# A change to a kernel

A Trainium2 kernel in Tile for eight cores. Each change is traced through the code before it is run; then its result is given, and at the end why.

## The kernel

This version passes the check below.

~~~python
import concourse.bass as bass
from concourse import mybir
F32 = mybir.dt.float32
BF = mybir.dt.bfloat16
FH = mybir.dt.float16
U32 = mybir.dt.uint32
I32 = mybir.dt.int32
ALU = mybir.AluOpType
AF = mybir.ActivationFunctionType
AX = mybir.AxisListType
C8 = ("core_a", "core_b", "hbm")
GROUPS = [list(range(8))]
BIG = 1.0e16
CAP = 384
NCH = CAP // 128
WIN = 208
LOS = (0, 48)
FORCE_DENSE = False
def input_shard_spec():
    return {"x": (C8, None), "adj": (C8, None)}
class K:
    pass
def kernel(tc, ins, outs):
    nc = tc.nc
    with (
        tc.sbuf_pool(name="cst", bufs=1) as cst,
        tc.sbuf_pool(name="wk", bufs=2) as wk,
        tc.sbuf_pool(name="wk4", bufs=4) as wk4,
        tc.tile_pool(name="ps", bufs=8, space=bass.MemoryType.PSUM) as psp,
        tc.tile_pool(name="dr", bufs=1, space=bass.MemoryType.DRAM) as dr,
    ):
        body(tc, nc, ins, outs[0], cst, wk, wk4, psp, dr)
def body(tc, nc, ins, out, cst, wk, wk4, psp, dr):
    v, s, t, g, sp = nc.vector, nc.scalar, nc.tensor, nc.gpsimd, nc.sync
    def psf():
        return psp.tile([128, 512], F32, name="psf", tag="ps")
    def psb():
        return psp.tile([128, 1024], BF, name="psb", tag="ps")
    def mm(o, l, r, first, last):
        t.matmul(o, l, r, start=first, stop=last)
    def T(name, shape, dt=BF, tag=None):
        return cst.tile(shape, dt, name=name, tag=tag or name)
    def cp(eng, o, i):
        if eng is s:
            s.copy(o, i)
        else:
            eng.tensor_copy(o, i)
    ET_ = mybir.EngineType
    plan = []
    def at(when, fn):
        plan.append((when, len(plan), fn))
    def run_plan():
        todo = sorted(plan, key=lambda e: (e[0], e[1]))
        plan.clear()
        with tc.manual_schedule(engines={ET_.PE, ET_.Activation, ET_.DVE}):
            for _, _, fn in todo:
                fn()
    s.preload_act_table_set("natural_log_exp_and_others")
    x0 = T("x0", [128, 2, 256])
    sp.dma_start(out=x0[:], in_=ins["x"][:, :].rearrange("(a p) c -> p a c", p=128))
    adj = T("adj", [128, 2, 2048])
    for a in range(2):
        for hf in range(2):
            sp.dma_start(
                out=adj[:, a, hf * 1024 : hf * 1024 + 1024],
                in_=ins["adj"][a * 128 : a * 128 + 128, hf * 1024 : hf * 1024 + 1024],
            )
    def load(name, shape, src, dt=BF, eng=sp):
        w = T(name, shape, dt)
        eng.dma_start(out=w[:], in_=src)
        return w
    nw = load("nw", [128, 2], ins["L0_gnn_node_w"][:, :].rearrange("(c p) o -> p (c o)", p=128))
    E = load("E", [128, 2, 256], ins["L0_gnn_edge_w"][:, :].rearrange("(c p) e -> p c e", p=128))
    fc1 = T("fc1", [128, 4, 2, 256])
    for e in range(0, 4, 2):
        sp.dma_start(out=fc1[:, e : e + 2, :, :], in_=ins["L0_ffn_fc1_w"][e : e + 2, :, :].rearrange("e (c p) i -> p e c i", p=128))
    g0b = load("g0b", [1, 256], ins["L0_gnn_bias"][:].unsqueeze(0))
    gt5 = T("gt5", [5, 256])
    sp.dma_start(out=gt5[0:4, :], in_=ins["L0_ffn_gate_w"][:, :])
    sp.dma_start(out=gt5[4:5, :], in_=ins["L0_ffn_thr_w"][:, :])
    W0 = load("W0", [128, 2, 256], ins["L0_gnn_weight"][:, :].rearrange("(c p) e -> p c e", p=128))
    fc2 = T("fc2", [128, 4, 2, 256])
    for e in range(0, 4, 2):
        sp.dma_start(out=fc2[:, e : e + 2, :, :], in_=ins["L0_ffn_fc2_w"][e : e + 2, :, :].rearrange("e (c p) o -> p e c o", p=128))
    lA = T("lA", [128, 2, 4, 32])
    lB = T("lB", [128, 256])
    v.memset(lA[:], 0.0)
    v.memset(lB[:], 0.0)
    for c in range(2):
        sp.dma_start(
            out=lA[:, c, :, 0:16],
            in_=ins["L0_ffn_lora_A"][:, c * 128 : c * 128 + 128, :].rearrange("e p r -> p e r"),
        )
    for e in range(4):
        sp.dma_start(out=lB[e * 32 : e * 32 + 16, :], in_=ins["L0_ffn_lora_B"][e, :, :])
    mx8 = load("mx8", [8, 256], ins["L1_ffn_mixer_w"][:, :])
    mxb = load("mxb", [1, 8], ins["L1_ffn_mixer_b"][:].unsqueeze(0))
    eb = load("eb", [8, 256], ins["L1_ffn_expert_biases"][:, :])
    Wk = T("Wk", [128, 2, 8, 64])
    Wv = T("Wv", [128, 2, 8, 64])
    Wq = T("Wq", [128, 2, 8, 64])
    Wo = T("Wo", [128, 4, 256])
    ew = T("ew", [128, 8, 2, 256])
    def l1_loads():
        v.memset(Wk[0:1, 0, 0, 0:1], 0.0)
        for w_, nm in ((Wk, "L1_gnn_Wks"), (Wv, "L1_gnn_Wvs")):
            for c in range(2):
                sp.dma_start(out=w_[:, c, :, :], in_=ins[nm][:, c * 128 : c * 128 + 128, :].rearrange("h p k -> p h k"))
        sp.dma_start(out=Wo[:], in_=ins["L1_gnn_Wo"][:, :, :].rearrange("(u w) k o -> (w k) u o", w=2))
        for c in range(2):
            sp.dma_start(out=Wq[:, c, :, :], in_=ins["L1_gnn_Wqs"][:, c * 128 : c * 128 + 128, :].rearrange("h p k -> p h k"))
        for k in range(0, 8, 2):
            sp.dma_start(out=ew[:, k : k + 2, :, :], in_=ins["L1_ffn_expert_weights"][k : k + 2, :, :].rearrange("e (c p) i -> p e c i", p=128))
    at(29.3, l1_loads)
    onesf = T("onesf", [128, 128], F32)
    onesb = T("onesb", [1, 128])
    epsc = T("epsc", [128, 1], F32)
    code = T("code", [128, 2048], FH)
    v.memset(onesf[:], 1.0)
    v.memset(epsc[:], 1e-5)
    v.memset(onesb[:], 1.0)
    identf = T("identf", [128, 128], F32)
    ident = T("ident", [128, 128])
    for q in range(4):
        g.iota(code[:, q * 512 : q * 512 + 512], pattern=[[1, 512]], base=1 + q * 512, channel_multiplier=0, allow_small_or_imprecise_dtypes=True)
        if q == 0:
            g.affine_select(identf[:], onesf[:], pattern=[[1, 128]], compare_op=ALU.is_equal, fill=0.0, base=0, channel_multiplier=-1)
    tri = T("tri", [128, 128], FH)
    nones = T("nones", [128, 32], F32)
    gc = T("gc", [128, 4], F32)
    halfm = T("halfm", [128, 2], FH)
    skc = T("skc", [128, NCH, 16], F32)
    ob64 = T("ob64", [128, 128], FH)
    dup = T("dup", [128, 4, 4, 32], FH)
    Pz = [[T(f"Pz{w}{i}", [128, 256]) for i in range(3)] for w in range(2)]
    v.memset(tri[:], 0.0)
    v.memset(nones[:], -1.0)
    v.memset(halfm[:], 0.0)
    v.memset(halfm[0:64, 0:1], 1.0)
    v.memset(halfm[64:128, 1:2], 1.0)
    for j in range(4):
        b = slice(j * 32, j * 32 + 32)
        for i, val in enumerate(((0.0, 0.0, WIN + 0.5, -1.0e6), (384.0, 128.0, 1.0e6, LOS[1] - 0.5))[j % 2]):
            v.memset(gc[b, i : i + 1], val)
    v.memset(ob64[:], 0.0)
    for j in range(2):
        v.memset(ob64[j * 64 : j * 64 + 64, j * 64 : j * 64 + 64], 1.0)
    for w in range(2):
        for i in range(3):
            if w == 0:
                v.memset(Pz[w][i][:, WIN:256], 0.0)
            else:
                v.memset(Pz[w][i][:, 0 : LOS[1]], 0.0)
    def consts1():
        for j in range(4):
            b = slice(j * 32, j * 32 + 32)
            g.affine_select(
                tri[b, b], (nones if j % 2 else onesf)[b, 0:32], pattern=[[1, 32]],
                compare_op=ALU.is_ge if j % 2 else ALU.is_gt, fill=0.0, base=0, channel_multiplier=-1,
            )
        g.iota(skc[:], pattern=[[-128, NCH], [1, 16]], base=0, channel_multiplier=-1, allow_small_or_imprecise_dtypes=True)
    ln = {}
    def ln_stats(key, xt, aa):
        for a in aa:
            st = T(f"st{key}{a}", [128, 6], F32)
            v.bn_stats(out=st[:], in_=xt[:, a, :])
            ln[key, a] = st
    def ln_stats2(key, aa):
        for a in aa:
            mv = T(f"mv{key}{a}", [128, 2], F32)
            v.bn_aggr(out=mv[:], in_=ln[key, a][:])
            rs = T(f"rs{key}{a}", [128, 1], F32)
            s.activation(rs[:], mv[:, 1:2], AF.Ln, bias=epsc[:])
            s.activation(rs[:], rs[:], AF.Exp, scale=-0.5)
            ln[key, a] = (mv, rs)
    def ln_apply(key, xt, xn, aa):
        for a in aa:
            mv, rs = ln[key, a]
            v.tensor_scalar(
                out=xn[:, a, :], in0=xt[:, a, :], scalar1=mv[:, 0:1], scalar2=rs[:],
                op0=ALU.subtract, op1=ALU.mult,
            )
    def rowsT(xn, xT, aa, eng):
        p = psb()
        n = len(aa) * 128
        for c in range(2):
            for i, a in enumerate(aa):
                o = c * n + i * 128
                t.transpose(p[:, o : o + 128], xn[:, a, c * 128 : c * 128 + 128], ident[:])
        cp(eng, xT[:, :, aa[0] * 128 : aa[0] * 128 + n], p[:, 0 : 2 * n].rearrange("p (c r) -> p c r", c=2))
    def wpiece(w_flat, srcs, b, eng, scale=None):
        p = psb()
        for i, sr in enumerate(srcs):
            t.transpose(p[:, i * 128 : i * 128 + 128], sr, ident[:])
        o = w_flat[:, b * 128 : (b + len(srcs)) * 128]
        if scale is not None and eng is s:
            s.mul(o, p[:, 0 : len(srcs) * 128], scale)
        elif scale is not None:
            v.tensor_scalar(out=o, in0=p[:, 0 : len(srcs) * 128], scalar1=scale, scalar2=None, op0=ALU.mult)
        else:
            cp(eng, o, p[:, 0 : len(srcs) * 128])
    def wt_at(when, step, name, srcs, outshape, engs=(s,), scale=None):
        w = T(name, outshape)
        axes = " ".join(f"x{i}" for i in range(len(outshape) - 1))
        flat = w[:].rearrange(f"p {axes} -> p ({axes})")
        for n, b in enumerate(range(0, len(srcs), 4)):
            at(when + n * step, lambda b=b, n=n: wpiece(flat, srcs[b : b + 4], b, engs[n % len(engs)], scale))
        return w
    xn0 = T("xn0", [128, 2, 256])
    xnT0 = T("xnT0", [128, 2, 256])
    lg = T("lg", [128, 2], F32)
    def ident_():
        v.tensor_copy(ident[:], identf[:])
    at(9.5, ident_)
    at(11.0, lambda: ln_stats(0, x0, (0, 1)))
    at(11.5, lambda: ln_stats2(0, (0, 1)))
    at(12.7, lambda: ln_apply(0, x0, xn0, (0, 1)))
    at(14.2, lambda: rowsT(xn0, xnT0, (0, 1), s))
    def logits():
        plg = psf()
        for a in range(2):
            for c in range(2):
                mm(plg[:, a : a + 1], xnT0[:, c, a * 128 : a * 128 + 128], nw[:, c : c + 1], c == 0, c == 1)
        s.copy(lg[:], plg[:, 0:2])
    at(15.0, logits)
    ag0 = dr.tile([2048, 256], BF, name="ag0")
    lgall = T("lgall", [128, 8, 2], F32)
    cand = T("cand", [128, 2, 32], FH)
    cand2 = T("cand2", [128, 2, 32], FH)
    J = T("J", [128, 2, 17], FH)
    rowsum = T("rowsum", [128, 2], F32)
    junk = T("junk", [128, 2048])
    deg = T("deg", [128, 2], F32)
    degh = T("degh", [128, 2], FH)
    off = T("off", [128, 2], F32)
    off1 = T("off1", [128, 2], F32)
    end = T("end", [128, 2], F32)
    vals = T("vals", [128, 2, 4, 512], FH, tag="UT1")
    R = T("R", [128, 2, CAP], FH)
    slot1 = code[:, 0:CAP]
    idx = [T(f"idx{a}", [128, NCH, 2], U32) for a in range(2)]
    def seg_mul(a, q, eng):
        sl = slice(q * 512, q * 512 + 512)
        eng.tensor_tensor(out=vals[:, a, q, :], in0=adj[:, a, sl], in1=code[:, sl], op=ALU.mult)
    def seg_max(a, q):
        v.max(out=cand[:, a, q * 8 : q * 8 + 8], in_=vals[:, a, q, :])
    def top16(a):
        v.max(out=J[:, a, 0:8], in_=cand[:, a, :])
        v.match_replace(out=cand2[:, a, :], in_to_replace=J[:, a, 0:8], in_values=cand[:, a, :], imm_value=0.0)
        v.max(out=J[:, a, 8:16], in_=cand2[:, a, :])
        has = wk.tile([128, 16], F32, name="has")
        v.tensor_scalar(out=has[:], in0=J[:, a, 0:16], scalar1=0.5, scalar2=0.0, op0=ALU.is_gt, op1=ALU.add, accum_out=deg[:, a : a + 1])
        v.tensor_copy(degh[:, a : a + 1], deg[:, a : a + 1])
    Jp = [T(f"Jp{a}", [128, 2, 17], FH) for a in range(2)]
    def slots(a):
        poff = psf()
        mm(poff[:, 0:1], tri[:], degh[:, a : a + 1], True, True)
        v.tensor_scalar(out=off[:, a : a + 1], in0=poff[:, 0:1], scalar1=gc[:, 0:1], scalar2=None, op0=ALU.add)
        v.tensor_scalar(out=off1[:, a : a + 1], in0=off[:, a : a + 1], scalar1=1.0, scalar2=None, op0=ALU.add)
        v.tensor_add(end[:, a : a + 1], off[:, a : a + 1], deg[:, a : a + 1])
        v.tensor_copy(J[:, a, 16:17], off[:, a : a + 1])
        cl = wk.tile([128, CAP], FH, name="cl")
        v.tensor_scalar(out=cl[:], in0=slot1, scalar1=off1[:, a : a + 1], scalar2=end[:, a : a + 1], op0=ALU.max, op1=ALU.min)
        v.tensor_tensor(
            out=Jp[a][:], in0=J[:, a, :].unsqueeze(1).to_broadcast([128, 2, 17]),
            in1=halfm[:].unsqueeze(2).to_broadcast([128, 2, 17]), op=ALU.mult,
        )
        v.tensor_tensor(out=R[:, a, :], in0=cl[:], in1=slot1, op=ALU.is_equal)
    psl = {}
    def select(a):
        psel = psf()
        psl[a] = psel
        for c in range(NCH):
            mm(psel[:, c * 34 : c * 34 + 34], R[:, a, c * 128 : c * 128 + 128], Jp[a][:].rearrange("p h k -> p (h k)"), True, True)
    def indices(a):
        pv = psl[a][:, 0 : NCH * 34].rearrange("p (c h k) -> p c h k", c=NCH, h=2)
        oh = wk.tile([128, NCH, 2, 16], F32, name="oh")
        for c in range(1):
            v.tensor_tensor(
                out=oh[:], in0=skc[:].unsqueeze(2).to_broadcast([128, NCH, 2, 16]),
                in1=pv[:, :, :, 16:17].to_broadcast([128, NCH, 2, 16]), op=ALU.add,
            )
        v.scalar_tensor_tensor(out=oh[:], in0=oh[:], scalar=0.0, in1=pv[:, :, :, 0:16], op0=ALU.is_equal, op1=ALU.mult)
        codes = wk.tile([128, NCH, 2], F32, name="codes")
        v.tensor_reduce(out=codes[:], in_=oh[:], axis=AX.X, op=ALU.add)
        v.tensor_scalar(out=codes[:], in0=codes[:], scalar1=-1.0, scalar2=0.0, op0=ALU.add, op1=ALU.max)
        v.tensor_scalar(out=idx[a][:], in0=codes[:], scalar1=2047.0, scalar2=None, op0=ALU.min)
    for q in range(4):
        at(12.0 + q, lambda q=q: seg_mul(0, q, g if q == 3 else v))
        at(12.1 + q, lambda q=q: seg_max(0, q))
    at(15.05, lambda: seg_mul(1, 0, g))
    at(15.06, consts1)
    for q in range(1, 4):
        at(15.07 + q * 0.01, lambda q=q: seg_mul(1, q, g))
    at(16.0, lambda: top16(0))
    at(16.8, lambda: seg_max(1, 0))
    at(17.0, lambda: slots(0))
    at(18.5, lambda: select(0))
    at(18.6, lambda: seg_max(1, 1))
    at(18.7, lambda: indices(0))
    at(20.5, lambda: seg_max(1, 2))
    at(20.6, lambda: seg_max(1, 3))
    at(20.7, lambda: top16(1))
    at(22.0, lambda: slots(1))
    at(23.0, lambda: select(1))
    at(23.4, lambda: indices(1))
    for a in range(2):
        at(12.75 + 2.1 * a, lambda a=a: s.activation(junk[:], adj[:, a, :], AF.Copy, accum_out=rowsum[:, a : a + 1]))
    M0 = T("M0", [128, 2, 256])
    qt0 = T("qt0", [128, 2, 256])
    x0b = T("x0b", [128, 2, 256], F32)
    ET = wt_at(16.0, 1, "ET", [E[:, dc, c * 128 : c * 128 + 128] for c in range(2) for dc in range(2)], [128, 2, 256])
    def m0_():
        pm = psf()
        for dc in range(2):
            for c in range(2):
                mm(pm[:, dc * 256 : dc * 256 + 256], ET[:, c, dc * 128 : dc * 128 + 128], ET[:, c, :], c == 0, c == 1)
        s.mul(M0[:].rearrange("p c e -> p (c e)"), pm[:], -1.0)
    def qt0_():
        pq = psf()
        for ec in range(2):
            for dc in range(2):
                mm(pq[:, ec * 256 : ec * 256 + 256], M0[:, dc, ec * 128 : ec * 128 + 128], xnT0[:, dc, :], dc == 0, dc == 1)
        s.copy(qt0[:].rearrange("p c r -> p (c r)"), pq[:])
    def x0b_():
        pb = psf()
        mm(pb[:, 0:256], onesb[:], g0b[:], True, True)
        for a in range(2):
            v.tensor_tensor(out=x0b[:, a, :], in0=x0[:, a, :], in1=pb[:, 0:256], op=ALU.add)
    at(17.5, m0_)
    at(18.0, qt0_)
    at(29.1, x0b_)
    nd = {}
    na = T("na", [128, 2], F32)
    def node1():
        m1 = wk.tile([128, 1], F32, name="m1")
        v.reduce_max(out=m1[:], in_=lgall[:].rearrange("p r a -> p (r a)"), axis=AX.X)
        pt = psf()
        t.transpose(pt[0:1, 0:128], m1[:], identf[:])
        nd["pt"] = pt
    def node2():
        m2 = wk.tile([1, 1], F32, name="m2")
        v.tensor_reduce(out=m2[:], in_=nd["pt"][0:1, 0:128], axis=AX.X, op=ALU.max, negate=True)
        pt2 = psf()
        mm(pt2[:, 0:1], onesf[0:1, :], m2[:], True, True)
        nd["pt2"] = pt2
    def node3():
        nmax = wk.tile([128, 1], F32, name="nmax")
        v.tensor_copy(nmax[:], nd["pt2"][:, 0:1])
        ex = wk.tile([128, 16], F32, name="ex")
        es = wk.tile([128, 1], F32, name="es")
        s.activation(ex[:], lgall[:].rearrange("p r a -> p (r a)"), AF.Exp, bias=nmax[:], accum_out=es[:])
        s.activation(na[:], lg[:], AF.Exp, bias=nmax[:])
        pt3 = psf()
        mm(pt3[:, 0:1], onesf[:], es[:], True, True)
        nd["pt3"] = pt3
    def node4():
        rt = wk.tile([128, 1], F32, name="rt")
        v.reciprocal(rt[:], nd["pt3"][:, 0:1])
        v.tensor_scalar(out=na[:], in0=na[:], scalar1=rt[:], scalar2=None, op0=ALU.mult)
    at(27.35, node1)
    at(27.55, node2)
    at(27.9, node3)
    at(28.6, node4)
    selfc = T("selfc", [128, 2], F32)
    selfn = T("selfn", [128, 2], F32)
    spos = T("spos", [128, 2], F32)
    flag = T("flag", [128, 1], I32)
    nf = T("nf", [128, 1], F32)
    offw = T("offw", [128, 2, 3], F32)
    offwh = T("offwh", [128, 2, 3], FH)
    ck = {}
    def selfcode():
        pv = nc.vector.partition_id()
        for a in range(2):
            sj = wk.tile([128, 128], F32, name="sj")
            v.tensor_tensor_reduce(
                out=sj[:], in0=identf[:], in1=code[:, bass.ds(pv * 256 + a * 128, 128)], scale=1.0, scalar=0.0,
                op0=ALU.mult, op1=ALU.add, accum_out=selfc[:, a : a + 1],
            )
    def windows():
        v.tensor_scalar(out=offw[:, :, 0], in0=off[:], scalar1=gc[:, 1:2], scalar2=1.0, op0=ALU.subtract, op1=ALU.add)
        v.tensor_scalar(out=offw[:, :, 1], in0=end[:], scalar1=gc[:, 1:2], scalar2=None, op0=ALU.subtract)
    def rowinfo():
        for a in range(2):
            has = wk.tile([128, 16], F32, name="has2")
            v.tensor_scalar(out=has[:], in0=J[:, a, 0:16], scalar1=selfc[:, a : a + 1], scalar2=0.0, op0=ALU.is_equal, op1=ALU.add, accum_out=selfn[:, a : a + 1])
            has = wk.tile([128, 16], F32, name="has3")
            v.tensor_scalar(out=has[:], in0=J[:, a, 0:16], scalar1=selfc[:, a : a + 1], scalar2=0.0, op0=ALU.is_gt, op1=ALU.add, accum_out=spos[:, a : a + 1])
        v.tensor_add(offw[:, :, 2], offw[:, :, 0], spos[:])
        v.tensor_copy(offwh[:], offw[:])
        ptot = psf()
        mm(ptot[:, 0:2], ob64[:], degh[:], True, True)
        pd = psf()
        for j in range(4):
            mm(pd[:, j * 6 : j * 6 + 6], dup[:, j, :, :].rearrange("p w m -> p (w m)"), offwh[:].rearrange("p a k -> p (a k)"), True, True)
        ck["tot"], ck["pd"] = ptot, pd
    def complete():
        bad = wk.tile([128, 10], F32, name="bad")
        v.tensor_tensor(out=bad[:, 0:2], in0=rowsum[:], in1=deg[:], op=ALU.not_equal)
        v.tensor_scalar(out=bad[:, 2:4], in0=selfn[:], scalar1=1.0, scalar2=None, op0=ALU.not_equal)
        v.tensor_scalar(out=bad[:, 4:6], in0=offw[:, :, 1], scalar1=gc[:, 2:3], scalar2=None, op0=ALU.is_gt)
        v.tensor_scalar(out=bad[:, 6:8], in0=offw[:, :, 0], scalar1=1.0, scalar2=gc[:, 3:4], op0=ALU.subtract, op1=ALU.is_lt)
        v.tensor_scalar(out=bad[:, 8:10], in0=ck["tot"][:, 0:2], scalar1=CAP + 0.5, scalar2=None, op0=ALU.is_gt)
        nbad = wk.tile([128, 1], F32, name="nbad")
        v.tensor_reduce(out=nbad[:], in_=bad[:], axis=AX.X, op=ALU.add)
        pbad = psf()
        mm(pbad[:, 0:1], onesf[:], nbad[:], True, True)
        ck["bad"] = pbad
    def flags():
        v.tensor_scalar(out=flag[:], in0=ck["bad"][:, 0:1], scalar1=0.0, scalar2=None, op0=ALU.is_gt)
        if FORCE_DENSE:
            v.memset(flag[:], 1)
        v.tensor_scalar(out=nf[:], in0=flag[:], scalar1=-1.0, scalar2=1.0, op0=ALU.mult, op1=ALU.add)
    maskA = T("maskA", [128, 2, 256])
    maskD = [[T(f"maskD{ti}{w}", [128, WIN]) for w in range(2)] for ti in range(4)]
    dsc = T("dsc", [128, 4, 2, 3], F32)
    def mask0(a):
        cl = wk.tile([128, 256], FH, name="cl0")
        v.tensor_scalar(out=cl[:], in0=code[:, 0:256], scalar1=offw[:, a, 0:1], scalar2=offw[:, a, 1:2], op0=ALU.max, op1=ALU.min)
        ne = wk.tile([128, 256], FH, name="ne0")
        v.tensor_tensor(out=ne[:], in0=cl[:], in1=code[:, 0:256], op=ALU.not_equal)
        v.tensor_scalar(out=maskA[:, a, :], in0=ne[:], scalar1=BIG, scalar2=None, op0=ALU.mult)
    def mask1(ti, w):
        a, j = ti // 2, (ti % 2) * 2 + w
        sl = code[:, LOS[w] : LOS[w] + WIN]
        md = maskD[ti][w]
        cl = wk.tile([128, WIN], FH, name="cl1")
        g.tensor_scalar(out=cl[:], in0=sl, scalar1=dsc[:, j, a, 0:1], scalar2=dsc[:, j, a, 1:2], op0=ALU.max, op1=ALU.min)
        dd = wk.tile([128, WIN], FH, name="dd1")
        g.tensor_tensor(out=dd[:], in0=cl[:], in1=sl, op=ALU.subtract)
        g.tensor_tensor(out=dd[:], in0=dd[:], in1=dd[:], op=ALU.mult)
        eq = wk.tile([128, WIN], BF, name="eq1")
        g.tensor_scalar(out=eq[:], in0=dd[:], scalar1=0.5, scalar2=BIG, op0=ALU.is_gt, op1=ALU.mult)
        sb = wk.tile([128, WIN], BF, name="sb1")
        g.tensor_scalar(out=sb[:], in0=sl, scalar1=dsc[:, j, a, 2:3], scalar2=-0.01, op0=ALU.is_equal, op1=ALU.mult)
        g.tensor_tensor(out=md[:], in0=eq[:], in1=sb[:], op=ALU.add)
    at(22.9, selfcode)
    at(27.4, windows)
    at(27.6, lambda: mask0(0))
    at(28.0, rowinfo)
    at(28.4, complete)
    at(28.9, flags)
    at(29.2, lambda: v.tensor_copy(dsc[:].rearrange("p j a k -> p (j a k)"), ck["pd"][:, 0:24]))
    at(30.4, lambda: mask0(1))
    at(21.9, lambda: v.tensor_copy(dup[:], identf[:].rearrange("p (j m) -> p j m", j=4).unsqueeze(2).to_broadcast([128, 4, 4, 32])))
    gwT = T("gwT", [128, 2, 8])
    mwT = T("mwT", [128, 2, 8])
    BFm = T("BFm", [128, 256])
    def gates():
        p = psb()
        for c in range(2):
            t.transpose(p[:, c * 8 : c * 8 + 5], gt5[:, c * 128 : c * 128 + 128], ident[0:5, 0:5])
        s.copy(gwT[:, :, 0:5], p[:, 0:16].rearrange("p (c k) -> p c k", c=2)[:, :, 0:5])
    def mixers():
        p = psb()
        for c in range(2):
            t.transpose(p[:, c * 8 : c * 8 + 8], mx8[:, c * 128 : c * 128 + 128], ident[0:8, 0:8])
        s.copy(mwT[:].rearrange("p c k -> p (c k)"), p[:, 0:16])
    def bfm():
        pbf = psf()
        for e in range(4):
            for oc in range(2):
                mm(pbf[e * 32 : e * 32 + 32, 0:256], BT[:, oc, e * 32 : e * 32 + 32], fc2T[:, oc, e, :], oc == 0, oc == 1)
        s.copy(BFm[:], pbf[:, 0:256])
    at(19.9, gates)
    at(44.9, mixers)
    fc1T = wt_at(18.7, 0.75, "fc1T", [fc1[:, e, hc, ic * 128 : ic * 128 + 128] for e in range(4) for ic in range(2) for hc in range(2)], [128, 4, 2, 256])
    fc2T = wt_at(23.5, 0.8, "fc2T", [fc2[:, e, dc, oc * 128 : oc * 128 + 128] for oc in range(2) for e in range(4) for dc in range(2)], [128, 2, 4, 256])
    BT = wt_at(27.45, 1, "BT", [lB[:, oc * 128 : oc * 128 + 128] for oc in range(2)], [128, 2, 128])
    at(34.0, bfm)
    WkT = wt_at(38.6, 3.2, "WkT", [Wk[:, dc, 2 * u : 2 * u + 2, :].rearrange("p h k -> p (h k)") for u in range(4) for dc in range(2)], [128, 4, 256], scale=-0.125)
    WvT = wt_at(40.2, 3.2, "WvT", [Wv[:, dc, 2 * u : 2 * u + 2, :].rearrange("p h k -> p (h k)") for u in range(4) for dc in range(2)], [128, 4, 256])
    Wvo = T("Wvo", [128, 2, 8, 256])
    def wvo(h, eng):
        u, rows = h // 2, slice((h % 2) * 64, (h % 2) * 64 + 64)
        p = psf()
        for dc in range(2):
            mm(p[:, dc * 256 : dc * 256 + 256], WvT[rows, u, dc * 128 : dc * 128 + 128], Wo[rows, u, :], True, True)
        cp(eng, Wvo[:, :, h, :], p[:].rearrange("p (c o) -> p c o", c=2))
    def exchange0():
        with tc.collective(replica_groups=GROUPS, shared_outs=[ag0[:], lgall[:]], sems=2) as cc:
            r0, r1 = cc.sems
            i0 = cc.remote_dma_broadcast_einops(
                ag0[:].rearrange("(r a p) c -> r a p c", r=8, p=128), xn0[:], remote_sem=r0, repeat="R p a c -> S R a p c"
            )
            i1 = cc.remote_dma_broadcast_einops(lgall[:], lg[:], remote_sem=r1, repeat="R p a -> S p R a")
            cc.wait_inc(r0, i0, acquire=[ag0[:]])
            cc.wait_inc(r1, i1, acquire=[lgall[:]])
    def gather(name, src, a, hf, gs):
        gt = T(f"{name}{a}{hf}", [128, NCH, 256], tag=f"gat{a * 2 + hf}")
        for c in range(NCH):
            g.indirect_dma_start(
                out=gt[:, c, :], out_offset=None, in_=src,
                in_offset=bass.IndirectOffsetOnAxis(ap=idx[a][:, c, hf : hf + 1], axis=0),
            )
        gs[a * 2 + hf] = gt
    g0 = {}
    at(15.2, exchange0)
    at(20.4, lambda: [gather("ga", ag0[:], 0, hf, g0) for hf in range(2)])
    at(24.8, lambda: [gather("ga", ag0[:], 1, hf, g0) for hf in range(2)])
    run_plan()
    rv = nc.values_load(flag[0:1, 0:1], min_val=0, max_val=1)
    def dense(lvl, src, qt):
        nh = 1 if lvl == 0 else 8
        with tc.sbuf_pool(name=f"dn{lvl}", bufs=1) as dn:
            xr = dn.tile([128, 16, 256], BF, name="xr")
            sp.dma_start(out=xr[:], in_=src[:].rearrange("(j p) c -> p j c", p=128))
            xT = dn.tile([128, 2, 2048], BF, name="xT")
            for j in range(0, 16, 4):
                p = psb()
                for c in range(2):
                    for jj in range(4):
                        o = c * 512 + jj * 128
                        t.transpose(p[:, o : o + 128], xr[:, j + jj, c * 128 : c * 128 + 128], ident[:])
                for c in range(2):
                    v.tensor_copy(xT[:, c, j * 128 : j * 128 + 512], p[:, c * 512 : c * 512 + 512])
            mk = dn.tile([128, 2048], BF, name="mk")
            sm = dn.tile([128, 2048], F32, name="dsm")
            P = dn.tile([128, 2048], BF, name="dP")
            mn4 = dn.tile([128, 4], F32, name="mn4")
            mn = dn.tile([128, 1], F32, name="dmn")
            rsum = dn.tile([128, 1], F32, name="drs")
            for a in range(2):
                if lvl == 0:
                    v.tensor_scalar(out=mk[:], in0=adj[:, a, :], scalar1=0.0, scalar2=BIG, op0=ALU.is_le, op1=ALU.mult)
                else:
                    ey = dn.tile([128, 2048], BF, name="ey", tag="ep")
                    v.tensor_scalar(out=ey[:], in0=code[:], scalar1=selfc[:, a : a + 1], scalar2=None, op0=ALU.is_equal)
                    v.tensor_tensor(out=mk[:], in0=adj[:, a, :], in1=ey[:], op=ALU.max)
                    v.tensor_scalar(out=mk[:], in0=mk[:], scalar1=-BIG, scalar2=BIG, op0=ALU.mult, op1=ALU.add)
                    v.tensor_scalar(out=ey[:], in0=ey[:], scalar1=-0.01, scalar2=None, op0=ALU.mult)
                    v.tensor_tensor(out=mk[:], in0=mk[:], in1=ey[:], op=ALU.add)
                UTd = dn.tile([128, nh, 2, 128], BF, name="UTd")
                for h in range(nh):
                    lq = dn.tile([128, 2, 128], BF, name="lq")
                    for ec in range(2):
                        i = qt(a, h, ec)
                        o = lq[:, ec, :]
                        if lvl:
                            o = o.rearrange("p (w r) -> p w r", w=4)
                        v.tensor_copy(o, i)
                    for b in range(4):
                        ps = psf()
                        for ec in range(2):
                            mm(ps[:], lq[:, ec, :], xT[:, ec, b * 512 : b * 512 + 512], ec == 0, ec == 1)
                        v.tensor_tensor_reduce(
                            out=sm[:, b * 512 : b * 512 + 512], in0=ps[:], in1=mk[:, b * 512 : b * 512 + 512], scale=1.0, scalar=3.0e38,
                            op0=ALU.add, op1=ALU.min, accum_out=mn4[:, b : b + 1],
                        )
                    v.tensor_reduce(out=mn[:], in_=mn4[:], axis=AX.X, op=ALU.min)
                    s.activation(P[:], sm[:], AF.Exp, bias=mn[:], scale=-1.0, accum_out=rsum[:])
                    v.reciprocal(rsum[:], rsum[:])
                    v.tensor_scalar(out=P[:], in0=P[:], scalar1=rsum[:], scalar2=None, op0=ALU.mult)
                    if lvl == 0:
                        v.tensor_tensor(out=P[:], in0=P[:], in1=adj[:, a, :], op=ALU.mult)
                    PT = dn.tile([128, 16, 128], BF, name="dPT", tag="ep")
                    for j in range(0, 16, 8):
                        p = psb()
                        for jj in range(8):
                            t.transpose(p[:, jj * 128 : jj * 128 + 128], P[:, (j + jj) * 128 : (j + jj) * 128 + 128], ident[:])
                        s.copy(PT[:, j : j + 8, :].rearrange("p j r -> p (j r)"), p[:])
                    pu = psf()
                    for dc in range(2):
                        for j in range(16):
                            mm(pu[:, dc * 128 : dc * 128 + 128], xr[:, j, dc * 128 : dc * 128 + 128], PT[:, j, :], j == 0, j == 15)
                    v.tensor_copy(UTd[:, h, :, :], pu[:, 0:256].rearrange("p (c r) -> p c r", c=2))
                po = psf()
                for h in range(nh):
                    for dc in range(2):
                        mm(po[:, 0:256], UTd[:, h, dc, :], W0[:, dc, :] if lvl == 0 else Wvo[:, dc, h, :], h == 0 and dc == 0, h == nh - 1 and dc == 1)
                if lvl == 0:
                    v.scalar_tensor_tensor(out=x0b[:, a, :], in0=po[:, 0:256], scalar=na[:, a : a + 1], in1=x0b[:, a, :], op0=ALU.mult, op1=ALU.add)
                else:
                    v.tensor_tensor(out=x2[:, a, :], in0=x2[:, a, :], in1=po[:, 0:256], op=ALU.add)
    with tc.If(rv > 0):
        dense(0, ag0, lambda a, h, ec: qt0[:, ec, a * 128 : a * 128 + 128])
    x1 = T("x1", [128, 2, 256], F32)
    x2 = T("x2", [128, 2, 256], F32)
    xts = {}
    st = {}
    def make_xt(key, gs, ti, eng):
        p = psb()
        for c in range(NCH):
            for ec in range(2):
                o = ec * CAP + c * 128
                t.transpose(p[:, o : o + 128], gs[ti][:, c, ec * 128 : ec * 128 + 128], ident[:])
        xt = wk4.tile([128, 2, CAP], BF, name="xt")
        cp(eng, xt[:].rearrange("p c r -> p (c r)"), p[:, 0 : 2 * CAP])
        xts[key, ti] = xt
    def soft_min(key, ps, mask, n):
        sm = wk4.tile([128, 256], F32, name="sm")
        mn = wk4.tile([128, 1], F32, name="mn")
        v.tensor_tensor_reduce(out=sm[:, 0:n], in0=ps, in1=mask, scale=1.0, scalar=3.0e38, op0=ALU.add, op1=ALU.min, accum_out=mn[:])
        pe = wk4.tile([128, 256], BF, name="pe")
        rsum = wk4.tile([128, 1], F32, name="rsum")
        s.activation(pe[:, 0:n], sm[:, 0:n], AF.Exp, bias=mn[:], scale=-1.0, accum_out=rsum[:])
        st[key] = (pe, rsum)
    def soft_norm(key, out, n):
        pe, rsum = st.pop(key)
        ri = wk4.tile([128, 1], F32, name="ri")
        v.reciprocal(ri[:], rsum[:])
        v.tensor_scalar(out=out, in0=pe[:, 0:n], scalar1=ri[:], scalar2=nf[:], op0=ALU.mult, op1=ALU.mult)
    def a0_scores(a):
        ps = psf()
        for j in range(4):
            for ec in range(2):
                r = a * 128 + j * 32
                w = j % 2
                mm(ps[j * 32 : j * 32 + 32, 0:256], qt0[:, ec, r : r + 32], xts[0, a * 2 + j // 2][:, ec, w * 128 : w * 128 + 256], ec == 0, ec == 1)
        soft_min((0, a), ps[:, 0:256], maskA[:, a, :], 256)
    def a0_norm(a):
        P = wk.tile([128, 256], BF, name="P0")
        soft_norm((0, a), P[:], 256)
        st["P0", a] = P
    def a0_T(a):
        P = st.pop(("P0", a))
        p = psb()
        for c in range(2):
            t.transpose(p[:, c * 128 : c * 128 + 128], P[:, c * 128 : c * 128 + 128], ident[:])
        PT = wk.tile([128, 2, 128], BF, name="PT0")
        v.tensor_copy(PT[:].rearrange("p c r -> p (c r)"), p[:, 0:256])
        st["PT0", a] = PT
    def a0_U(a):
        PT = st.pop(("PT0", a))
        pu = psf()
        for j in range(4):
            w = j % 2
            for dc in range(2):
                o = dc * 128 + j * 32
                for c in range(2):
                    mm(pu[:, o : o + 32], g0[a * 2 + j // 2][:, w + c, dc * 128 : dc * 128 + 128], PT[:, c, j * 32 : j * 32 + 32], c == 0, c == 1)
        UT = wk.tile([128, 2, 128], BF, name="UT0")
        s.copy(UT[:].rearrange("p c r -> p (c r)"), pu[:, 0:256])
        po = psf()
        for dc in range(2):
            mm(po[:, 0:256], UT[:, dc, :], W0[:, dc, :], dc == 0, dc == 1)
        v.scalar_tensor_tensor(out=x1[:, a, :], in0=po[:, 0:256], scalar=na[:, a : a + 1], in1=x0b[:, a, :], op0=ALU.mult, op1=ALU.add)
    xn1 = T("xn1", [128, 2, 256])
    xnT1 = T("xnT1", [128, 2, 256])
    hT = T("hT", [128, 4, 2, 256], tag="fc2")
    wg = T("wg", [128, 2, 4], F32)
    def gating1(a):
        pg = psf()
        st["pg", a] = pg
        for c in range(2):
            mm(pg[:, 0:5], xnT1[:, c, a * 128 : a * 128 + 128], gwT[:, c, 0:5], c == 0, c == 1)
    def gating2(a):
        pg = st.pop(("pg", a))
        gm = wk.tile([128, 1], F32, name="gm")
        v.tensor_reduce(out=gm[:], in_=pg[:, 0:4], axis=AX.X, op=ALU.max)
        t5 = wk.tile([128, 5], F32, name="t5")
        v.tensor_scalar(out=t5[:, 4:5], in0=pg[:, 4:5], scalar1=-1.0, scalar2=None, op0=ALU.mult)
        v.tensor_scalar(out=t5[:, 0:4], in0=pg[:, 0:4], scalar1=gm[:], scalar2=None, op0=ALU.subtract)
        s.activation(t5[:], t5[:], AF.Exp)
        st["t5", a] = t5
    def gating3(a):
        t5 = st.pop(("t5", a))
        den = wk.tile([128, 2], F32, name="den")
        v.tensor_reduce(out=den[:, 0:1], in_=t5[:, 0:4], axis=AX.X, op=ALU.add)
        v.tensor_scalar(out=den[:, 1:2], in0=t5[:, 4:5], scalar1=4.0, scalar2=4.0, op0=ALU.mult, op1=ALU.add)
        v.reciprocal(den[:], den[:])
        wgt = wk.tile([128, 4], F32, name="wgt")
        v.tensor_scalar(out=wgt[:], in0=t5[:, 0:4], scalar1=den[:, 0:1], scalar2=den[:, 1:2], op0=ALU.mult, op1=ALU.subtract)
        ws = wk.tile([128, 1], F32, name="ws")
        v.tensor_scalar(out=wgt[:], in0=wgt[:], scalar1=0.0, scalar2=0.0, op0=ALU.max, op1=ALU.add, accum_out=ws[:])
        v.scalar_tensor_tensor(out=ws[:], in0=ws[:], scalar=0.0, in1=ws[:], op0=ALU.is_equal, op1=ALU.add)
        v.reciprocal(ws[:], ws[:])
        v.tensor_scalar(out=wg[:, a, :], in0=wgt[:], scalar1=ws[:], scalar2=None, op0=ALU.mult)
    def hidden(a, e2):
        ph = psf()
        for e in range(2):
            for hc in range(2):
                o = (e * 2 + hc) * 128
                for ic in range(2):
                    mm(ph[:, o : o + 128], fc1T[:, e2 * 2 + e, ic, hc * 128 : hc * 128 + 128], xnT1[:, ic, a * 128 : a * 128 + 128], ic == 0, ic == 1)
        o = hT[:, e2 * 2 : e2 * 2 + 2, :, a * 128 : a * 128 + 128].rearrange("p e c r -> p (e c) r")
        i = ph[:].rearrange("p (u r) -> p u r", u=4)
        if e2 == 0:
            s.activation(o, i, AF.Relu)
        else:
            v.tensor_relu(o, i)
    def lora(a):
        plo = psf()
        for e in range(4):
            for hc in range(2):
                mm(plo[:, e * 32 : e * 32 + 32], hT[:, e, hc, a * 128 : a * 128 + 128], lA[:, hc, e, :], hc == 0, hc == 1)
        low = wk.tile([128, 4, 32], BF, name="low")
        v.tensor_tensor(
            out=low[:], in0=plo[:, 0:128].rearrange("p (e r) -> p e r", r=32),
            in1=wg[:, a, :].unsqueeze(2).to_broadcast([128, 4, 32]), op=ALU.mult,
        )
        p = psb()
        t.transpose(p[:, 0:128], low[:].rearrange("p e r -> p (e r)"), ident[:])
        loT = wk.tile([128, 128], BF, name="loT")
        s.copy(loT[:], p[:, 0:128])
        pf = psf()
        mm(pf[:, 0:256], loT[:], BFm[:], True, True)
        v.tensor_tensor(out=x2[:, a, :], in0=x1[:, a, :], in1=pf[:, 0:256], op=ALU.add)
    xn2 = T("xn2", [128, 2, 256])
    xnT2 = T("xnT2", [128, 2, 256])
    for a in range(2):
        b = 29.6 + 5.8 * a
        at(b - 2.6, lambda a=a: make_xt(0, g0, a * 2, s))
        at(b + 0.3, lambda a=a: make_xt(0, g0, a * 2 + 1, s))
        at(b + 1.3, lambda a=a: a0_scores(a))
        at(b + 3.0, lambda a=a: a0_norm(a))
        at(b + 3.6, lambda a=a: a0_T(a))
        at(b + 4.3, lambda a=a: a0_U(a))
        at(b + 6.5, lambda a=a: ln_stats(1, x1, (a,)))
        at(b + 6.7, lambda a=a: ln_stats2(1, (a,)))
        at(b + 7.9, lambda a=a: ln_apply(1, x1, xn1, (a,)))
        at(b + 8.3, lambda a=a: rowsT(xn1, xnT1, (a,), s))
        at(b + 9.2, lambda a=a: gating1(a))
        at(b + 9.3, lambda a=a: hidden(a, 0))
        at(b + 9.5, lambda a=a: gating2(a))
        at(b + 9.8, lambda a=a: hidden(a, 1))
        at(b + 10.2, lambda a=a: gating3(a))
        at(b + 11.2, lambda a=a: lora(a))
        at(b + 13.5, lambda a=a: ln_stats(2, x2, (a,)))
        at(b + 13.7, lambda a=a: ln_stats2(2, (a,)))
        at(b + 14.9, lambda a=a: ln_apply(2, x2, xn2, (a,)))
        at(b + 15.3, lambda a=a: rowsT(xn2, xnT2, (a,), s))
    for h in range(8):
        at(45.5 + 1.0 * h, lambda h=h: wvo(h, s if h % 2 else v))
    for ti in range(4):
        for w in range(2):
            at(31.0, lambda ti=ti, w=w: mask1(ti, w))
    ag1 = dr.tile([2048, 256], BF, name="ag1")
    def exchange1():
        with tc.collective(replica_groups=GROUPS, shared_outs=[ag1[:]], sems=2) as cc:
            agv = ag1[:].rearrange("(r a p) c -> r a p c", r=8, p=128)
            incs = []
            for a in range(2):
                incs.append(cc.remote_dma_broadcast_einops(agv[:, a, :, :], xn2[:, a, :], remote_sem=cc.sems[a], repeat="R p c -> S R p c"))
            for a in range(2):
                cc.wait_inc(cc.sems[a], incs[a], acquire=[ag1[:]])
    qT = T("qT", [128, 4, 256])
    qt1 = T("qt1", [128, 2, 8, 8, 32])
    g1 = {}
    def q_(a, u2):
        p = psf()
        for u in range(2):
            for dc in range(2):
                mm(p[:, u * 128 : u * 128 + 128], Wq[:, dc, 4 * u2 + 2 * u : 4 * u2 + 2 * u + 2, :].rearrange("p h k -> p (h k)"), xnT2[:, dc, a * 128 : a * 128 + 128], dc == 0, dc == 1)
        cp(s if u2 else v, qT[:, 2 * u2 : 2 * u2 + 2, a * 128 : a * 128 + 128], p[:, 0:256].rearrange("p (u r) -> p u r", u=2))
    def qt_(a, h):
        u, rows = h // 2, slice((h % 2) * 64, (h % 2) * 64 + 64)
        p = psf()
        for ec in range(2):
            mm(p[:, ec * 128 : ec * 128 + 128], WkT[rows, u, ec * 128 : ec * 128 + 128], qT[rows, u, a * 128 : a * 128 + 128], True, True)
        cp(s if h % 2 else v, qt1[:, :, a * 4 : a * 4 + 4, h, :], p[:, 0:256].rearrange("p (e j r) -> p e j r", e=2, j=4))
    at(52.0, exchange1)
    for a in range(2):
        b = 47.0 + 5.8 * a
        for u2 in range(2):
            at(b, lambda a=a, u2=u2: q_(a, u2))
        for h in range(8):
            at(b + 0.8 + 0.4 * h, lambda a=a, h=h: qt_(a, h))
    ewT = wt_at(54.5, 0.5, "ewT", [ew[:, k, oc, ic * 128 : ic * 128 + 128] for ic in range(2) for k in range(8) for oc in range(2)], [128, 2, 8, 256], engs=(s, v))
    at(53.0, lambda: [gather("gb", ag1[:], ti // 2, ti % 2, g1) for ti in range(4)])
    run_plan()
    with tc.If(rv > 0):
        dense(1, ag1, lambda a, h, ec: qt1[:, ec, 4 * a : 4 * a + 4, h, :])
    UT1 = T("UT1", [128, 2, 8, 256])
    x3 = T("x3", [128, 2, 256], F32)
    def b_scores(n):
        ti, w, gg = n // 4, (n // 2) % 2, n % 2
        lo = w * 128 + LOS[w]
        ps = psf()
        for ec in range(2):
            mm(ps[:, 0:WIN], qt1[:, ec, ti * 2 + w, gg * 4 : gg * 4 + 4, :].rearrange("p h r -> p (h r)"), xts[1, ti][:, ec, lo : lo + WIN], ec == 0, ec == 1)
        st["ps", n] = ps
    def b_min(n):
        ti, w = n // 4, (n // 2) % 2
        soft_min((1, n), st.pop(("ps", n))[:, 0:WIN], maskD[ti][w][:], WIN)
    def b_norm(n):
        w = (n // 2) % 2
        P = Pz[w][((n // 4) * 2 + n % 2) % 3]
        soft_norm((1, n), P[:, LOS[w] : LOS[w] + WIN], WIN)
        st["P1", n] = P
    def b_T(n):
        if n % 2 == 0:
            st["pT"] = psb()
        p = st["pT"]
        P = st.pop(("P1", n))
        for c in range(2):
            o = c * 256 + (n % 2) * 128
            t.transpose(p[:, o : o + 128], P[:, c * 128 : c * 128 + 128], ident[:])
    def b_PT(n, eng):
        PT = wk4.tile([128, 2, 256], BF, name="PT1")
        cp(eng, PT[:].rearrange("p c r -> p (c r)"), st["pT"][:, 0:512])
        st["PT1", n // 2] = PT
    def b_U(ti):
        for dc in range(2):
            pu = psf()
            for w in range(2):
                for c in range(2):
                    mm(pu[:, w * 256 : w * 256 + 256], g1[ti][:, w + c, dc * 128 : dc * 128 + 128], st["PT1", ti * 2 + w][:, c, :], c == 0, c == 1)
            cp(
                s if dc else v, UT1[:, dc, :, ti * 64 : ti * 64 + 64].rearrange("p h (w r) -> p w h r", w=2),
                pu[:].rearrange("p (w h r) -> p w h r", w=2, h=8),
            )
    def b_out(a, h2):
        if h2 == 0:
            st["po", a] = psf()
        po = st["po", a]
        for h in range(2 * h2, 2 * h2 + 2):
            for dc in range(2):
                mm(po[:, 0:256], UT1[:, dc, h, a * 128 : a * 128 + 128], Wvo[:, dc, h, :], h == 0 and dc == 0, h == 7 and dc == 1)
        if h2 == 3:
            v.tensor_tensor(out=x3[:, a, :], in0=x2[:, a, :], in1=po[:, 0:256], op=ALU.add)
    xn3 = T("xn3", [128, 2, 256])
    xnT3 = T("xnT3", [128, 2, 256])
    ce = T("ce", [128, 2, 8], F32)
    cT = T("cT", [8, 256])
    fin = T("fin", [128, 2, 256])
    def mix1(a):
        pg = psf()
        for c in range(2):
            mm(pg[:, 0:8], xnT3[:, c, a * 128 : a * 128 + 128], mwT[:, c, :], c == 0, False)
        mm(pg[:, 0:8], onesb[:], mxb[:], False, True)
        st["pm", a] = pg
    def mix2(a):
        pg = st.pop(("pm", a))
        gm = wk.tile([128, 1], F32, name="gm2")
        v.tensor_reduce(out=gm[:], in_=pg[:, 0:8], axis=AX.X, op=ALU.max, negate=True)
        ws = wk.tile([128, 1], F32, name="ws2")
        s.activation(ce[:, a, :], pg[:, 0:8], AF.Exp, bias=gm[:], accum_out=ws[:])
        st["ws", a] = ws
    def mix3(a):
        ws = st.pop(("ws", a))
        v.reciprocal(ws[:], ws[:])
        v.tensor_scalar(out=ce[:, a, :], in0=ce[:, a, :], scalar1=ws[:], scalar2=None, op0=ALU.mult)
        cb = wk.tile([128, 8], BF, name="cb")
        v.tensor_copy(cb[:], ce[:, a, :])
        p = psb()
        t.transpose(p[0:8, 0:128], cb[:], ident[:])
        s.copy(cT[:, a * 128 : a * 128 + 128], p[0:8, 0:128])
    def mix4(a):
        pb = psf()
        mm(pb[:, 0:256], cT[:, a * 128 : a * 128 + 128], eb[:], True, True)
        v.tensor_tensor(out=x3[:, a, :], in0=x3[:, a, :], in1=pb[:, 0:256], op=ALU.add)
    def zmm(a, kp):
        pz = psf()
        for dc in range(2):
            mm(pz[:], xnT3[:, dc, a * 128 : a * 128 + 128], ewT[:, dc, kp * 2 : kp * 2 + 2, :].rearrange("p k o -> p (k o)"), dc == 0, dc == 1)
        st["z", a, kp] = pz
    def zacc(a, kp):
        pz = st.pop(("z", a, kp))
        for k in range(2):
            last = kp == 3 and k == 1
            v.scalar_tensor_tensor(
                out=(fin if last else x3)[:, a, :], in0=pz[:, k * 256 : k * 256 + 256], scalar=ce[:, a, kp * 2 + k : kp * 2 + k + 1],
                in1=x3[:, a, :], op0=ALU.mult, op1=ALU.add,
            )
    for ti in range(4):
        at(4 * ti - 3.2, lambda ti=ti: make_xt(1, g1, ti, s))
        at(4 * ti + 5.6, lambda ti=ti: b_U(ti))
    for n in range(16):
        at(n - 1.5, lambda n=n: b_scores(n))
        at(n - 0.5, lambda n=n: b_min(n))
        at(n + 0.6, lambda n=n: b_norm(n))
        at(n + 0.8, lambda n=n: b_T(n))
        if n % 2:
            at(n + 0.9, lambda n=n: b_PT(n, s if n % 4 == 1 else v))
    for a in range(2):
        b = 8 * a + 10.5
        for h2 in range(4):
            at(b + 0.6 * h2, lambda a=a, h2=h2: b_out(a, h2))
        at(b + 2.2, lambda a=a: ln_stats(3, x3, (a,)))
        at(b + 2.4, lambda a=a: ln_stats2(3, (a,)))
        at(b + 3.6, lambda a=a: ln_apply(3, x3, xn3, (a,)))
        at(b + 4.0, lambda a=a: rowsT(xn3, xnT3, (a,), s))
        at(b + 4.7, lambda a=a: mix1(a))
        at(b + 4.8, lambda a=a: mix2(a))
        for kp in range(4):
            at(b + 5.0 + kp * 0.8, lambda a=a, kp=kp: zmm(a, kp))
            at(b + 5.9 + kp * 0.8, lambda a=a, kp=kp: zacc(a, kp))
        at(b + 5.85, lambda a=a: mix3(a))
        at(b + 7.0, lambda a=a: mix4(a))
    every = T("every", [128, 2, 8, 256], tag="qt1")
    def exchange2():
        with tc.collective(replica_groups=GROUPS, shared_outs=[every[:]], sems=2) as cc:
            incs = []
            for a in range(2):
                incs.append(cc.remote_dma_broadcast_einops(every[:, a, :, :], fin[:, a, :], remote_sem=cc.sems[a], repeat="R p c -> S p R c"))
            for a in range(2):
                cc.wait_inc(cc.sems[a], incs[a], acquire=[every[:, a, :, :]])
    at(100, exchange2)
    run_plan()
    ov = out[:, :].rearrange("(r a p) c -> p r a c", r=8, p=128)
    for a in range(2):
        sp.dma_start(out=ov[:, :, a, :], in_=every[:, a, :, :])
~~~

## The check

Each version is built for the chip and then run in the instruction-level simulator with its race detector on. The run must end, and the outputs must be finite and agree with the reference within bounds. A version can fail by a data race, a semaphore race, a deadlock, NaN or inf, wrong values, a read of memory that it has not written, or a refusal by the build. The simulator fills memory that was never written with NaN and refuses most reads of bytes that still belong to an earlier tile. Tile gives a tile its slot at its first write; tiles of one tag take their slots in the order in which the code first writes them, while other ready work may be reordered; a deadlock over slots is found when the kernel is built. The race detector takes semaphore waits and drains, with what follows from them, as order. Queue order serves between TensorE's matmuls and transposes, except in the row-tile case below; on another engine it does not order a compute instruction's write after an earlier compute instruction's read, whatever the distance. It also counts as data races, when nothing orders them, two engines on one PSUM bank and 32-partition quadrant, reads included; two matmuls from different row tiles of one tiling mode into one bank and quadrant; and two Pool instructions in which different Q7 cores both read or both write the same 16 partitions, the cores being counted from each operand's start partition. A wait on an engine's compute instruction covers its earlier compute instructions. Most reads of SBUF or PSUM bytes last written under another tensor's name are refused, padding included.

## Change 1, to the kernel above

~~~diff
--- before.py
+++ after.py
@@ -421,6 +421,16 @@
         ne = wk.tile([128, 256], FH, name="ne0")
         v.tensor_tensor(out=ne[:], in0=cl[:], in1=code[:, 0:256], op=ALU.not_equal)
         v.tensor_scalar(out=maskA[:, a, :], in0=ne[:], scalar1=BIG, scalar2=None, op0=ALU.mult)
+    def mask1v(ti, w):
+        a, j = ti // 2, (ti % 2) * 2 + w
+        sl = code[:, LOS[w] : LOS[w] + WIN]
+        cl = wk.tile([128, WIN], FH, name="cl1v")
+        v.tensor_scalar(out=cl[:], in0=sl, scalar1=dsc[:, j, a, 0:1], scalar2=dsc[:, j, a, 1:2], op0=ALU.max, op1=ALU.min)
+        sb = wk.tile([128, WIN], BF, name="sb1v")
+        v.tensor_scalar(out=sb[:], in0=sl, scalar1=dsc[:, j, a, 2:3], scalar2=-0.01, op0=ALU.is_equal, op1=ALU.mult)
+        ne = wk.tile([128, WIN], BF, name="ne1v")
+        v.tensor_tensor(out=ne[:], in0=cl[:], in1=sl, op=ALU.not_equal)
+        v.scalar_tensor_tensor(out=maskD[ti][w][:], in0=ne[:], scalar=BIG, in1=sb[:], op0=ALU.mult, op1=ALU.add)
     def mask1(ti, w):
         a, j = ti // 2, (ti % 2) * 2 + w
         sl = code[:, LOS[w] : LOS[w] + WIN]
@@ -499,8 +509,6 @@
     at(15.2, exchange0)
     at(20.4, lambda: [gather("ga", ag0[:], 0, hf, g0) for hf in range(2)])
     at(24.8, lambda: [gather("ga", ag0[:], 1, hf, g0) for hf in range(2)])
-    run_plan()
-    rv = nc.values_load(flag[0:1, 0:1], min_val=0, max_val=1)
     def dense(lvl, src, qt):
         nh = 1 if lvl == 0 else 8
         with tc.sbuf_pool(name=f"dn{lvl}", bufs=1) as dn:
@@ -573,8 +581,16 @@
                     v.scalar_tensor_tensor(out=x0b[:, a, :], in0=po[:, 0:256], scalar=na[:, a : a + 1], in1=x0b[:, a, :], op0=ALU.mult, op1=ALU.add)
                 else:
                     v.tensor_tensor(out=x2[:, a, :], in0=x2[:, a, :], in1=po[:, 0:256], op=ALU.add)
-    with tc.If(rv > 0):
-        dense(0, ag0, lambda a, h, ec: qt0[:, ec, a * 128 : a * 128 + 128])
+    regs = {}
+    def fallback0():
+        regs["rv"] = nc.values_load(flag[0:1, 0:1], min_val=0, max_val=1)
+        with tc.If(regs["rv"] > 0):
+            dense(0, ag0, lambda a, h, ec: qt0[:, ec, a * 128 : a * 128 + 128])
+    def fallback1():
+        with tc.If(regs["rv"] > 0):
+            dense(1, ag1, lambda a, h, ec: qt1[:, ec, 4 * a : 4 * a + 4, h, :])
+    at(30.45, fallback0)
+    at(61.0, fallback1)
     x1 = T("x1", [128, 2, 256], F32)
     x2 = T("x2", [128, 2, 256], F32)
     xts = {}
@@ -722,10 +738,13 @@
         at(b + 14.9, lambda a=a: ln_apply(2, x2, xn2, (a,)))
         at(b + 15.3, lambda a=a: rowsT(xn2, xnT2, (a,), s))
     for h in range(8):
-        at(45.5 + 1.0 * h, lambda h=h: wvo(h, s if h % 2 else v))
-    for ti in range(4):
-        for w in range(2):
-            at(31.0, lambda ti=ti, w=w: mask1(ti, w))
+        at(52.2 + 0.9 * h, lambda h=h: wvo(h, s if h % 2 else v))
+    for i in range(8):
+        ti, w = i // 2, i % 2
+        if i < 6:
+            at((31.0, 34.2, 37.2, 40.0, 43.2, 49.0)[i], lambda ti=ti, w=w: mask1v(ti, w))
+        else:
+            at(30.9, lambda ti=ti, w=w: mask1(ti, w))
     ag1 = dr.tile([2048, 256], BF, name="ag1")
     def exchange1():
         with tc.collective(replica_groups=GROUPS, shared_outs=[ag1[:]], sems=2) as cc:
@@ -757,11 +776,8 @@
             at(b, lambda a=a, u2=u2: q_(a, u2))
         for h in range(8):
             at(b + 0.8 + 0.4 * h, lambda a=a, h=h: qt_(a, h))
-    ewT = wt_at(54.5, 0.5, "ewT", [ew[:, k, oc, ic * 128 : ic * 128 + 128] for ic in range(2) for k in range(8) for oc in range(2)], [128, 2, 8, 256], engs=(s, v))
+    ewT = wt_at(55.5, 0.5, "ewT", [ew[:, k, oc, ic * 128 : ic * 128 + 128] for ic in range(2) for k in range(8) for oc in range(2)], [128, 2, 8, 256], engs=(s, v))
     at(53.0, lambda: [gather("gb", ag1[:], ti // 2, ti % 2, g1) for ti in range(4)])
-    run_plan()
-    with tc.If(rv > 0):
-        dense(1, ag1, lambda a, h, ec: qt1[:, ec, 4 * a : 4 * a + 4, h, :])
     UT1 = T("UT1", [128, 2, 8, 256])
     x3 = T("x3", [128, 2, 256], F32)
     def b_scores(n):
@@ -854,31 +870,33 @@
                 out=(fin if last else x3)[:, a, :], in0=pz[:, k * 256 : k * 256 + 256], scalar=ce[:, a, kp * 2 + k : kp * 2 + k + 1],
                 in1=x3[:, a, :], op0=ALU.mult, op1=ALU.add,
             )
+    A0, U = 63.0, 0.8
     for ti in range(4):
-        at(4 * ti - 3.2, lambda ti=ti: make_xt(1, g1, ti, s))
-        at(4 * ti + 5.6, lambda ti=ti: b_U(ti))
+        at(A0 + (4 * ti - 3.2) * U, lambda ti=ti: make_xt(1, g1, ti, s))
+        at(A0 + (4 * ti + 5.6) * U, lambda ti=ti: b_U(ti))
     for n in range(16):
-        at(n - 1.5, lambda n=n: b_scores(n))
-        at(n - 0.5, lambda n=n: b_min(n))
-        at(n + 0.6, lambda n=n: b_norm(n))
-        at(n + 0.8, lambda n=n: b_T(n))
+        at(A0 + (n - 1.5) * U, lambda n=n: b_scores(n))
+        at(A0 + (n - 0.5) * U, lambda n=n: b_min(n))
+        at(A0 + (n + 0.6) * U, lambda n=n: b_norm(n))
+        at(A0 + (n + 0.8) * U, lambda n=n: b_T(n))
         if n % 2:
-            at(n + 0.9, lambda n=n: b_PT(n, s if n % 4 == 1 else v))
+            at(A0 + (n + 0.9) * U, lambda n=n: b_PT(n, s if n % 4 == 1 else v))
     for a in range(2):
-        b = 8 * a + 10.5
+        b = A0 + (8 * a + 10.5) * U
         for h2 in range(4):
-            at(b + 0.6 * h2, lambda a=a, h2=h2: b_out(a, h2))
-        at(b + 2.2, lambda a=a: ln_stats(3, x3, (a,)))
-        at(b + 2.4, lambda a=a: ln_stats2(3, (a,)))
-        at(b + 3.6, lambda a=a: ln_apply(3, x3, xn3, (a,)))
-        at(b + 4.0, lambda a=a: rowsT(xn3, xnT3, (a,), s))
-        at(b + 4.7, lambda a=a: mix1(a))
-        at(b + 4.8, lambda a=a: mix2(a))
+            at(b + 0.5 * h2, lambda a=a, h2=h2: b_out(a, h2))
+        b += 2.0
+        at(b + 0.0, lambda a=a: ln_stats(3, x3, (a,)))
+        at(b + 0.4, lambda a=a: ln_stats2(3, (a,)))
+        at(b + 1.1, lambda a=a: ln_apply(3, x3, xn3, (a,)))
+        at(b + 1.5, lambda a=a: rowsT(xn3, xnT3, (a,), s))
+        at(b + 2.1, lambda a=a: mix1(a))
+        at(b + 2.2, lambda a=a: mix2(a))
         for kp in range(4):
-            at(b + 5.0 + kp * 0.8, lambda a=a, kp=kp: zmm(a, kp))
-            at(b + 5.9 + kp * 0.8, lambda a=a, kp=kp: zacc(a, kp))
-        at(b + 5.85, lambda a=a: mix3(a))
-        at(b + 7.0, lambda a=a: mix4(a))
+            at(b + 2.3 + kp * 0.8, lambda a=a, kp=kp: zmm(a, kp))
+            at(b + 3.2 + kp * 0.8, lambda a=a, kp=kp: zacc(a, kp))
+        at(b + 2.9, lambda a=a: mix3(a))
+        at(b + 4.0, lambda a=a: mix4(a))
     every = T("every", [128, 2, 8, 256], tag="qt1")
     def exchange2():
         with tc.collective(replica_groups=GROUPS, shared_outs=[every[:]], sems=2) as cc:
@@ -887,7 +905,7 @@
                 incs.append(cc.remote_dma_broadcast_einops(every[:, a, :, :], fin[:, a, :], remote_sem=cc.sems[a], repeat="R p c -> S p R c"))
             for a in range(2):
                 cc.wait_inc(cc.sems[a], incs[a], acquire=[every[:, a, :, :]])
-    at(100, exchange2)
+    at(1000, exchange2)
     run_plan()
     ov = out[:, :].rearrange("(r a p) c -> p r a c", r=8, p=128)
     for a in range(2):
~~~

### Trace

1. Hunks in order.
 - `mask1v` is new. It runs on VectorE, uses wk tags cl1v, sb1v and ne1v ([128, 208], 2 bytes), and writes `maskD[ti][w]`.
 - The first `run_plan()` and the plain `values_load` go.
 - `fallback0` (30.45) and `fallback1` (61.0) put the load, both Ifs and `dense` inside the plan.
 - `wvo` moves to 52.2 + 0.9h. Six masks go to `mask1v` at 31.0 to 49.0, and masks 6 and 7 stay on `mask1` at 30.9.
 - `ewT` moves to 55.5. The second `run_plan()` and its If go.
 - The last stage is rescaled by `A0, U = 63.0, 0.8`, with new layer-norm and mixer offsets.
 - `exchange2` moves to 1000.

2. Does one sorted plan read a name before it exists? All of the first two plans now interleave by time.
 - First gathers are at 20.4 and 24.8. `make_xt(0, g0, 0)` is at 27.0, and the four are at 27.0, 29.9, 32.8 and 35.7, so `g0` is filled.
 - `bfm` is now really at 34.0, with BT at 27.45 and fc2T ending at 23.5+2.4=25.9. Its reader `lora(0)` is at 40.8.
 - WkT is at 38.6 and 41.8, after `l1_loads` at 29.3; `qt_` starts at 47.8.
 - WvT ends at 43.4; `wvo` starts at 52.2.
 - `mixers` is at 44.9, and mwT is first read after 73.

 Every producer is earlier in the list.

3. Shared cst tags. hT takes the slot of fc2: the last fc2 read is at 25.9 and the first hT write at 29.6+9.3=38.9. UT1 takes vals' slot: vals ends at 20.6 and UT1 starts at 63+4.48=67.48. "gb" takes the gat slots at 53.0, after `a0_U(1)` at 39.7. `every` takes qt1 at 1000, after the last `b_scores` at 63+13.5·0.8=73.8. No tile is written over while a later read remains.

4. Does `fallback0` have its inputs at 30.45? flag is at 28.9, na 28.6, x0b 29.1, qt0 18.0, and ag0 comes from 15.2. Its write to x0b is read by `a0_U(0)` at 33.9. `regs["rv"]` is set before `fallback1` reads it. For `fallback1` at 61.0: Wvo ends at 52.2+6.3=58.5, qt1 at 52.8+0.8+2.8=56.4, x2 at 35.4+11.2=46.6, and exchange1 is at 52.0. The x2 update precedes `b_out`, which first reads x2 at 71.4+1.5=72.9. Whether the builder takes an If or a pool inside `manual_schedule` is not shown in these lines.

5. Is a PSUM tile held over an If, starving `dense`? Before 30.45, pd (28.0) is last read at 29.2 and bad (28.4) at 28.9, and `make_xt` at 29.9 copies its bank within the same call. Before 61.0, ewT's last piece is at 59.0 and `make_xt(1, g1, 0)` at 60.44 evacuates at once. Nothing on ps stays open; only wk4 tile `xt` lives across, and `dense` does not use that tag.

6. Space: the new tags are 3·416·2 = 2496 bytes, so the total is worth adding, with 32-byte padding. cst up to and including Pz is 49632. The ln tiles add 768 (50400). Through `idx` and Jp it is 67168, and through Wvo 98560. x1 to fin bring 130912, and the gat tags 6144: 137056. wk is 7200·2+2496 = 16896. wk4 is 4192·4 = 16768. That makes 170720. The larger dense pool is xr, xT and dsm 24576, mk, dP and ep 12288, UTd 4096, lq 512 and three small ones 96, that is 41568. Sum 212288. The Trainium skill's SBUF page gives 224 − 16, about 208 KiB, that is 212992. The margin is about 500 bytes; the two dense pools open one after the other, so they do not add. It fits, narrowly, if the builder holds no further bytes.

7. Are `mask1v`'s operands legal and its values equal? All tensors are SBUF starting at partition 0, so the two-input instructions start in one quadrant. The two pointer scalars are both F32. `cl` equals `sl` exactly when the code lies within the bounds; codes reach 256, exact in fp16. The result is ne·1e16 + sb, rounded to bf16. The old form rounded 1e16 first and then added −0.01, giving the same bf16 number; inside the window both give 0 or bf16(−0.01). Does `dsc` exist? It is written at 29.2, before 31.0. The mask for i=5 (ti=2, w=1) is written at 49.0, and `b_min` first reads it for n=10, at 63+7.6=70.6. No gap.

8. Pool work: `mask1` for ti=3, w=0 and 1 runs at 30.9, with two slots per tag and all operands on partitions 0 to 127 from start 0, so each Q7 core keeps its own 16 partitions. Only a subset of the former Pool work remains.

9. Last stage, in units. First trip n=0: scores 61.8, min 62.6, norm 63.48, T 63.64; n=1 T is 64.44 and PT 64.52; n=2 opens a new pT at 65.24, after PT. Middle: n=7 PT is 69.32, then `b_U(1)` at 70.68. End: n=15 PT is 75.72, `b_U(3)` 77.08, `b_out(1, 0)` 77.8. `b_out(0, 0)` at 71.4 follows `b_U(1)`. Two PT1 tiles are live at `b_U(ti)`, below four slots. Pz rotates three per window as before, since n order is kept.

10. Mixer, a=0, b=73.4: x3 is written at 72.9 and stats taken at 73.4. apply 74.5, transposes 74.9, mix1 75.5, mix2 75.6, mix3 76.3. `zacc` for kp=0 is at 76.6, so ce is already normalized. `mix4` at 77.4 ties with `zacc` kp=1; it only adds to x3, so either order is right. The last `zacc`, at 79.0, writes fin after `mix4`. fin for a=1 is earlier than 1000.

11. Could PSUM slots deadlock? Live at worst in the last stage: ps about 2, pT 1 or 2, po 1, pm 1, z 2 and one transient. That peak is not reached at once, because for one a po ends before z begins; overlap of a=0's mixer with a=1's scores stays at or below 8. With at most 8 live and every read following its write in one common program order on PE, ACT and DVE, no cycle forms.

12. Matmul shapes, row tiles and accumulate flags are untouched; `wvo` and `qt_` each use one row half per tile. Within one PSUM tile no new access pairs appear.

13. Weighing: no certain fault was found. The riskiest items are the If inside the manual schedule, which the printed lines cannot settle, and the space margin of about 500 bytes. The riskiest moved access is `dense(1)`'s read of Wvo at 61.0, closed by `at(52.2 + 0.9 * h, ...)` ending at 58.5. The forecast is a pass, with a build refusal as the main alternative.

Verdict before the run: it passes the check (chance of passing: 74 in 100).

### Result

The version passed the check.

## Why change 1 passed

A near version read memory that it had not written, or went out of bounds:

~~~text
concourse.bass_interp.WorkerFailure: Worker process crashed during simulation: 1 (exit code 1)
Worker 1 raised RuntimeError: Attempt to read data for sbuf tensor fin_281 (id: 112) accessed memory that's uninitialized
~~~

From that version to this one:

~~~diff
--- before.py
+++ after.py
@@ -906,5 +906,5 @@
             for a in range(2):
                 cc.wait_inc(cc.sems[a], incs[a], acquire=[every[:, a, :, :]])
-    at(82.5, exchange2)
+    at(1000, exchange2)
     run_plan()
     ov = out[:, :].rearrange("(r a p) c -> p r a c", r=8, p=128)
~~~

The order could most easily have broken at the final broadcast. `run_plan` sorts by time, so `exchange2` is traced where its number puts it, and Tile orders the send only after writes traced before it. The trace position comes from the code's `sorted(plan, ...)`; the ordering comes from Tile, which builds an instruction's dependencies from the accesses traced before it.

`fin` has one writer: `zacc` with `kp == 3 and k == 1`. After the rescale, `b` for a=1 is 63 + 18.5·0.8 + 2.0 = 79.8, so that write stands at 79.8 + 3.2 + 2.4 = 85.4; for a=0 it stands at 79.0. `at(1000, exchange2)` puts both before the send.

The near version had `at(82.5, exchange2)`: after 79.0 but before 85.4. The broadcast of `fin[:, 1, :]` was traced before any write of that half. The message names `fin_281` as uninitialized. It does not print the half, but 79.0 < 82.5 < 85.4: the a=0 half was traced as written before its send, so only the a=1 half is left. The two versions differ in this line alone.

`cc.wait_inc` cannot repair this: it only announces counts that later users of `every` wait for, and does not hold the send for `fin`. The kernel's earlier 100 would also lie beyond 85.4; that value with the new schedule was not run.

On a chip. No chip run of this version is shown, and a pass in the simulator leaves that open.

The trace in hindsight. The forecast was right. Step 10 decided it, with "fin for a=1 is earlier than 1000", though it gave a time only for a=0; the missing one is 85.4.

Step 13 named `dense(1)`'s read of Wvo as the riskiest moved access; its order holds (58.5 before 61.0), but the near version broke at the send of `fin`.

Step 11 rested partly on estimate ("about 2"). At 77.8 to 79.0, `b_out` of a=1 does overlap `zmm` and `zacc` of a=0, with all scores finished, so slots suffice.

The result settles two open doubts: the build takes an If and a pool inside the manual schedule (steps 4 and 13), and the space, 212288 against about 212,800 bytes, fits (step 6).

To carry over. When a change rescales the times in a sorted manual plan, recompute the latest writer of every buffer that a later broadcast sends, for each half, and compare it with the broadcast's own time; a completion wait on the receiving buffer does not order the source's write.
